# A change to a kernel

A Trainium2 kernel in Tile for eight cores. Each change is traced through the code before it is run; then its result is given, and at the end why.

## The inputs

From the reference program:

~~~python
kernel_name = 'mk_seq_postln_d1_jaxref_r8_bfee4a'
_drawn_inputs = setup_float32
def setup_float32(seed: int=0):
    np.random.seed(seed)
    _w = jnp.asarray
    def _L0_attn_setup():
        import jax, jax.numpy as jnp
        import numpy as np
        B, L, D, H = (2, 256, 128, 16)
        C = D // H
        SCALE = 1.0 / np.sqrt(D).astype(np.float32)
        key = jax.random.key(0)
        ks = jax.random.split(key, 5)
        return {'x': jax.random.normal(ks[0], (B, L, D), dtype=jnp.float32), 'w_qkv': jax.random.normal(ks[1], (3 * D, D), dtype=jnp.float32) * (1.0 / np.sqrt(D)), 'b_qkv': jax.random.normal(ks[2], (3 * D,), dtype=jnp.float32) * 0.02, 'w_o': jax.random.normal(ks[3], (D, D), dtype=jnp.float32) * (1.0 / np.sqrt(D)), 'b_o': jax.random.normal(ks[4], (D,), dtype=jnp.float32) * 0.02}
    _L0_attn_in = _L0_attn_setup()
    def _L0_ffn_setup():
        import jax, jax.numpy as jnp
        import numpy as np
        NUM_EXPERTS = 8
        N_EMBD = 128
        D_FF = 4 * N_EMBD
        B, S = (4, 256)
        key = jax.random.key(0)
        ks = jax.random.split(key, 6)
        x = jax.random.normal(ks[0], (B, S, N_EMBD), dtype=jnp.float32)
        gate_w = jax.random.normal(ks[1], (N_EMBD, NUM_EXPERTS), dtype=jnp.float32) * 0.02
        w1 = jax.random.normal(ks[2], (NUM_EXPERTS, N_EMBD, D_FF), dtype=jnp.float32) * 0.02
        b1 = jnp.zeros((NUM_EXPERTS, D_FF), dtype=jnp.float32)
        w2 = jax.random.normal(ks[3], (NUM_EXPERTS, D_FF, N_EMBD), dtype=jnp.float32) * 0.02
        b2 = jnp.zeros((NUM_EXPERTS, N_EMBD), dtype=jnp.float32)
        return {'x': x, 'gate_w': gate_w, 'w1': w1, 'b1': b1, 'w2': w2, 'b2': b2}
    _L0_ffn_in = _L0_ffn_setup()
    _d = {'L0_attn_x': _L0_attn_in['x'], 'L0_attn_w_qkv': _L0_attn_in['w_qkv'], 'L0_attn_b_qkv': _L0_attn_in['b_qkv'], 'L0_attn_w_o': _L0_attn_in['w_o'], 'L0_attn_b_o': _L0_attn_in['b_o'], 'L0_ffn_gate_w': _L0_ffn_in['gate_w'], 'L0_ffn_w1': _L0_ffn_in['w1'], 'L0_ffn_b1': _L0_ffn_in['b1'], 'L0_ffn_w2': _L0_ffn_in['w2'], 'L0_ffn_b2': _L0_ffn_in['b2']}
    _x0 = _d['L0_attn_x']
    _d['L0_attn_x'] = jax.random.normal(jax.random.fold_in(jax.random.key(0), 1), (8, 512, 128), dtype=_x0.dtype)
    del _x0
    return _d
def setup_float32(seed=0):
    import zlib
    import numpy as np
    out = dict(_drawn_inputs(seed))
    spreads = {'L0_ffn_b1': (0.0, 0.8), 'L0_ffn_b2': (0.0, 0.477)}
    factors = {'L0_attn_b_qkv': 4.89,
     'L0_attn_b_o': 5.421,
     'L0_ffn_gate_w': 3.068,
     'L0_ffn_w1': 6.179,
     'L0_ffn_w2': 5.617}
    for name, (base, spread) in spreads.items():
        noise = np.random.default_rng([zlib.crc32(name.encode()), seed]).standard_normal(out[name].shape)
        drawn = base * np.exp(spread * noise) if base else spread * noise
        out[name] = jnp.asarray(drawn.astype(out[name].dtype))
    for name, factor in factors.items():
        out[name] = (out[name] * factor).astype(out[name].dtype)
    return out
def setup_inputs():
    return {k: jnp.asarray(v).astype(jnp.bfloat16) for k, v in setup_float32(0).items()}
~~~

## The kernel

This version passes the check below. Parts that the changes do not touch are left out, as marked.

~~~python
import numpy as np
import concourse.bass as bass
import concourse.tile as tile
from concourse import mybir
from concourse.libnrt import get_dma_mask_from_physical, PhysicalAddress, ArmIdentity
BF = mybir.dt.bfloat16
F16 = mybir.dt.float16
F32 = mybir.dt.float32
I32 = mybir.dt.int32
U32 = mybir.dt.uint32
AF = mybir.ActivationFunctionType
OP = mybir.AluOpType
AX = mybir.AxisListType
ET = mybir.EngineType
SCALE = float(1.0 / np.sqrt(128.0))
EPS = 1e-5
CAP = 96
NS = 3
SAFE = 36.0
def input_shard_spec():
    return {"L0_attn_x": (("core_a", "core_b", "hbm"), None, None)}
def phys_of(arm, logical):
    for k in range(128):
        a = ArmIdentity(arm.node_id_4 * 128 + k, n=512 if arm.node_id_4 else 128)
        if a.logical == logical:
            return k
    raise AssertionError
def kernel(tc, ins, outs):
    nc = tc.nc
    out = outs[0]
    x = ins["L0_attn_x"]
    wqkv, bqkv = ins["L0_attn_w_qkv"], ins["L0_attn_b_qkv"]
    wo, bo = ins["L0_attn_w_o"], ins["L0_attn_b_o"]
    gw, w1, b1, w2, b2 = (ins["L0_ffn_" + k] for k in ("gate_w", "w1", "b1", "w2", "b2"))
    ar = np.arange(128)
    cf = np.zeros((128, 3 * 128 + 4 + 8 + 8), np.float32)
    cf[:, 0:128] = np.eye(128)
    cf[:, 128:256] = ar[:, None] < ar[None, :]
    cf[:, 256:384] = (ar[:, None] // 8) == (ar[None, :] // 8)
    for i in range(4):
        cf[:, 384 + i] = ((ar // 8) % 4 == i)
    for e in range(8):
        cf[:, 388 + e] = ar + CAP * e
        cf[0, 396 + e] = CAP * e
    cf_d = nc.inline_tensor(cf, name="constf")
    from contextlib import ExitStack
    with ExitStack() as st:
        P1 = st.enter_context(tc.tile_pool(name="p1", bufs=1))
# ... lines 49 to 56 stand in the diff
        x_sb = T([128, 4, 128], BF, "x_sb")
        nc.sync.dma_start(out=x_sb[:], in_=x[0].rearrange("(p t) d -> p t d", p=128))
        wq_sb = T([128, 3, 128], BF, "wq_sb")
        nc.scalar.dma_start(out=wq_sb[:], in_=wqkv[:, :].rearrange("(t p) d -> p t d", p=128))
        bq_sb = T([128, 3], BF, "bq_sb")
        nc.sync.dma_start(out=bq_sb[:], in_=bqkv[:].rearrange("(t p) -> p t", p=128))
        cst = T([128, 404], F32, "cst")
        nc.sync.dma_start(out=cst[:], in_=cf_d[:, :])
        wo_sb = T([128, 128], BF, "wo_sb")
        nc.sync.dma_start(out=wo_sb[:], in_=wo[:, :])
        gw_sb = T([128, 8], BF, "gw_sb")
        nc.sync.dma_start(out=gw_sb[:], in_=gw[:, :])
        w1_sb = T([128, 8, 512], BF, "w1_sb")
        nc.sync.dma_start(out=w1_sb[:], in_=w1[:, :, :].rearrange("e p f -> p e f"))
        bo_sb = T([128, 1], BF, "bo_sb")
        nc.sync.dma_start(out=bo_sb[:], in_=bo[:].rearrange("(e o) -> e o", o=1))
        b1r = T([128, 8, 512], BF, "b1r")
        w2_sb = T([128, 8, 4, 128], BF, "w2_sb")
# ... lines 75 to 118 stand in the diff
                nc.tensor.transpose(ps[:, n * 128:(n + 1) * 128], s, idb[:])
            copy(dst, ps[:, 0:128 * len(srcs)])
        xT = T([128, 512], BF, "xT")
        wT = T([128, 384], BF, "wT")
# ... lines 123 to 142 stand in the diff
                sl = slice(mc * 128, (mc + 1) * 128)
                nc.tensor.matmul(psv[:, sl], lhsT=xT[:, sl], rhs=wT[:, 256:384], start=True, stop=True)
            for i in range(4):
                src = psv[:].rearrange("p (m j c) -> p m j c", m=4, j=4)[:, :, :, 8 * i:8 * i + 8]
                dst = vz[:, i].rearrange("p m (j c) -> p m j c", j=4)[:, :, :, 8 * i:8 * i + 8]
                nc.vector.tensor_copy(dst, src)
                if i < 3:
                    nc.vector.tensor_scalar(kTm[:, i + 1, :], kT[:], cst[:, 385 + i:386 + i], None, op0=OP.mult)
        WG = T([128, 136], BF, "WG")
        WGl = T([128, 8], BF, "WGl")
        XG = T([128, 136], BF, "XG")
        brow = T([128, 136], BF, "brow")
        csn = T([128, 8], F32, "csn")
        trib = T([128, 128], BF, "trib")
# ... lines 157 to 179 stand in the diff
            nc.tensor.matmul(psg[:, 0:8], lhsT=wo_sb[:], rhs=gw_sb[:], start=True, stop=True)
            nc.tensor.matmul(psg[:, 8:16], lhsT=onesb[:], rhs=gw_sb[:], start=True, stop=True)
            nc.vector.tensor_copy(WG[:, 128:136], psg[:, 0:8])
            nc.vector.tensor_tensor(WGl[:], psg[:, 0:8], WG[:, 128:136], op=OP.subtract)
            nc.vector.tensor_scalar(csn[:], psg[:, 8:16], -1.0, None, op0=OP.mult)
        def derived_b():
            psb = psM.tile([1, 136], F32, name="ps_br", tag="m")
            kw = dict(skip_group_check=True)
            nc.tensor.matmul(psb[:, 0:128], lhsT=bo_sb[:], rhs=idb[:], start=True, stop=False, **kw)
            nc.tensor.matmul(psb[:, 128:136], lhsT=bo_sb[:], rhs=gw_sb[:], start=False, stop=False, **kw)
            nc.tensor.matmul(psb[:, 128:136], lhsT=bq_sb[:, 2:3], rhs=WGl[:], start=False, stop=False, **kw)
            nc.tensor.matmul(psb[:], lhsT=bq_sb[:, 2:3], rhs=WG[:], start=False, stop=True, **kw)
            nc.vector.tensor_copy(brow[0:1, :], psb[:])
            nc.vector.tensor_tensor(brow[32:33, :], psb[:], brow[0:1, :], op=OP.subtract)
        def guard(n):
            ps = psM.tile([128, 512], F32, name="ps_bd", tag="m")
            nc.tensor.matmul(ps[:], lhsT=blkb[:], rhs=sq[:, n, :], start=True, stop=True)
            nc.vector.tensor_reduce(mm[:, n:n + 1], ps[:], axis=AX.X, op=OP.max)
# ... lines 198 to 206 stand in the diff
            ps = psM.tile([128, 512], F32, name="ps_w1", tag="m")
            nc.tensor.matmul(ps[:], lhsT=nones[:], rhs=w1_sb[:, e, :], start=True, stop=False)
            nc.tensor.matmul(ps[:], lhsT=onr128[:], rhs=b1r[:, e, :], start=False, stop=True)
            return ps
# ... lines 211 to 220 stand in the diff
        def qk(u):
            c, i, jp = u // 8, (u // 2) % 4, u % 2
            S = psS.tile([128, 2, 512], F32, name="S")
            for mc in range(4):
                for hh in range(2):
                    r = slice(32 * (2 * jp + hh), 32 * (2 * jp + hh) + 32)
                    nc.tensor.matmul(S[:, hh, mc * 128:(mc + 1) * 128], lhsT=kTm[r, i, mc * 128:(mc + 1) * 128],
                                     rhs=qT[r, c * 128:(c + 1) * 128], start=True, stop=True,
                                     tile_position=(32 * (2 * jp + hh), 0))
            pt = PP.tile([128, 2, 512], BF, name="pt")
            nc.scalar.activation(pt[:], S[:], AF.Exp, scale=SCALE)
            return pt
        def av(nd, i, pts):
            kw = dict(skip_group_check=True)
            if i == 0:
                for j in range(4):
                    r = slice(32 * j, 32 * j + 32)
                    nc.tensor.matmul(nd[r, 0:256], lhsT=z32[:, 0:32], rhs=z32[:, 0:256], start=True, stop=False,
                                     tile_position=(0, 32 * j), **kw)
            for mc in range(4):
                for dn in range(2):
                    for j in range(4):
                        r = slice(32 * j, 32 * j + 32)
                        nc.tensor.matmul(nd[r, dn * 128:(dn + 1) * 128],
                                         lhsT=onz[:, i, :] if dn else vz[:, i, mc, r],
                                         rhs=pts[j // 2][:, j % 2, mc * 128:(mc + 1) * 128], start=False, stop=False,
                                         tile_position=(0, 32 * j), **kw)
            if i == 3:
                for j in range(4):
                    r = slice(32 * j, 32 * j + 32)
                    nc.tensor.matmul(nd[r, 0:256], lhsT=z32[:, 0:32], rhs=z32[:, 0:256], start=False, stop=True,
                                     tile_position=(0, 32 * j), **kw)
        def norm(t, nd, fast):
            rc = PW.tile([128, 128], F32, name="rc")
            if fast:
                lg = PW.tile([128, 128], F32, name="lg")
                nc.scalar.activation(lg[:], nd[:, 128:256], AF.Ln)
                nc.scalar.activation(rc[:], lg[:], AF.Exp, scale=-1.0)
            else:
                nc.vector.reciprocal(rc[:], nd[:, 128:256])
            nc.vector.tensor_tensor(headsT[:, t * 128:(t + 1) * 128], nd[:, 0:128], rc[:], op=OP.mult)
        def z_mm(t, xt=None, ht=None):
            sl = slice(t * 128, (t + 1) * 128)
            xt = xT[:, sl] if xt is None else xt
            ht = headsT[:, sl] if ht is None else ht
            pz = psM.tile([128, 136], F32, name="ps_z", tag="m")
            kw = dict(skip_group_check=True)
            nc.tensor.matmul(pz[:], lhsT=xt, rhs=XG[:], start=True, stop=False, **kw)
            nc.tensor.matmul(pz[:], lhsT=onr[:], rhs=brow[:], start=False, stop=False, **kw)
            nc.tensor.matmul(pz[:, 128:136], lhsT=ht, rhs=WGl[:], start=False, stop=False, **kw)
            nc.tensor.matmul(pz[:], lhsT=ht, rhs=WG[:], start=False, stop=True, **kw)
            return pz
        def ln_stats(src):
            bs = PW.tile([128, 6], F32, name="bs")
            nc.vector.bn_stats(bs[:], src)
            mv = PW.tile([128, 2], F32, name="mv")
            nc.vector.bn_aggr(mv[:], bs[:])
            ve = PW.tile([128, 1], F32, name="ve")
            nc.vector.tensor_scalar(ve[:], mv[:, 1:2], EPS, None, op0=OP.add)
            rs = PW.tile([128, 1], F32, name="rs")
            nc.gpsimd.tensor_tensor(rs[:], ve[:], mhalf[:], op=OP.pow)
            return mv, rs
        def onehot(t, pz, mv):
            L = PW.tile([128, 8], F32, name="L")
            nc.vector.scalar_tensor_tensor(L[:], csn[:], mv[:, 0:1], pz[:, 128:136], op0=OP.mult, op1=OP.add)
            mx = PW.tile([128, 8], F32, name="mx")
            nc.vector.max(mx[:], L[:])
            ix = PW.tile([128, 8], U32, name="ix")
# ... lines 289 to 291 left out
            nc.vector.tensor_scalar(oh[:, t, :], iota8[:], ixf[:], None, op0=OP.is_equal)
            return L, mx
        def x1_out(t, pz, mv, rs, which):
            dst = x1b if which == 0 else x1
            nc.vector.tensor_scalar(dst[:, t, :], pz[:, 0:128], mv[:, 0:1], rs[:], op0=OP.subtract, op1=OP.mult)
        def prob_pow(L, mx, rs):
            Ls = PW.tile([128, 8], F32, name="Ls")
            nc.vector.tensor_scalar(Ls[:], L[:], mx[:, 0:1], rs[:], op0=OP.subtract, op1=OP.mult)
            ex = PW.tile([128, 8], F32, name="ex")
            nc.gpsimd.tensor_tensor(ex[:], ebase[:], Ls[:], op=OP.pow)
            return ex
        def prob_sum(t, ex):
            sm = PW.tile([128, 1], F32, name="sm")
            nc.vector.reduce_sum(sm[:], ex[:], axis=AX.X)
            nc.vector.reciprocal(pw_[:, t:t + 1], sm[:])
        def post_dve(t, pz):
            mv, rs = ln_stats(pz[:, 0:128])
            L, mx = onehot(t, pz, mv)
            x1_out(t, pz, mv, rs, 0)
            x1_out(t, pz, mv, rs, 1)
            return prob_pow(L, mx, rs)
        def rank_mm(t):
            pk = psM.tile([128, 8], F32, name="ps_k", tag="m")
            nc.tensor.matmul(pk[:], lhsT=onr[:], rhs=baser[:], start=True, stop=False)
            for tt in range(t):
                nc.tensor.matmul(pk[:], lhsT=onesb[:], rhs=oh[:, tt, :], start=False, stop=False)
            nc.tensor.matmul(pk[:], lhsT=trib[:], rhs=oh[:, t, :], start=False, stop=True)
            return pk
        def rank_dve(t, pk):
            jk = PW.tile([128, 8], F32, name="jk")
            pos = PW.tile([128, 1], F32, name="pos")
            nc.vector.scalar_tensor_tensor(jk[:], pk[:], 1.0, oh[:, t, :], op0=OP.mult, op1=OP.mult, accum_out=pos[:])
            nc.vector.tensor_scalar(perm[:, t, :], iosl[:], pos[:], None, op0=OP.is_equal)
            dp = PW.tile([128, 128], F16, name="dp")
            nc.vector.tensor_scalar(dp[:], id16[:], pos[:], None, op0=OP.mult)
            return dp
        def pos_bc(t, dp):
            pp = psM.tile([128, 128], F32, name="ps_p", tag="m")
# ... lines 330 to 337 stand in the diff
        def gather_mm(h):
            ps = psM.tile([128, H], F32, name="ps_g", tag="m")
            for t in range(NS):
                nc.tensor.matmul(ps[:], lhsT=x1b[:, t, :], rhs=perm[:, t, h * H:(h + 1) * H],
                                 start=(t == 0), stop=(t == NS - 1))
            return ps
        def gather_ev(h, ps):
            nc.vector.tensor_scalar(xs[:, h * H:(h + 1) * H], ps[:], 1.0, None, op0=OP.add)
        def overflow():
# ... lines 347 to 357 stand in the diff
            for k in range(2):
                e = 2 * e2 + k
                for c in range(4):
                    nc.tensor.matmul(S[:, k, c * CAP:(c + 1) * CAP], lhsT=w1p[:, e, c * 128:(c + 1) * 128],
                                     rhs=xs[:, e * CAP:(e + 1) * CAP], start=True, stop=True)
            nc.scalar.activation(hs[:, 2 * e2:2 * e2 + 2].rearrange("p a b c -> p a (b c)"), S[:, :, 0:4 * CAP], AF.Gelu)
        ysb = T([128, 8, 128], BF, "ysb")
        def ffn2_sparse_mm(ps, h, ks):
            for k in ks:
                e = 4 * h + k
                for c in range(4):
                    nc.tensor.matmul(ps[0:CAP, k, :], lhsT=hs[:, e, c, :], rhs=w2_sb[:, e, c, :],
                                     start=(c == 0), stop=(c == 3))
        def ffn2_sparse_ev(ps, h):
            nc.vector.tensor_tensor(ysb[0:CAP, 4 * h:4 * h + 4, :], ps[0:CAP], b2bc[0:CAP, 4 * h:4 * h + 4, :], op=OP.add)
        def combine_mm(t):
            ps = psN.tile([128, 128], F32, name="ps_cb", tag="nd")
            for e in range(8):
                nc.tensor.matmul(ps[:], lhsT=permT[0:CAP, e, t * 128:(t + 1) * 128], rhs=ysb[0:CAP, e, :],
                                 start=(e == 0), stop=(e == 7))
            return ps
        def combine_acc(t, ps):
            a = PW.tile([128, 128], F32, name="acc_s")
            nc.vector.scalar_tensor_tensor(a[:], ps[:], pw_[:, t:t + 1], x1[:, t, :], op0=OP.mult, op1=OP.add)
            return a
        def final_out(dst, a, mv, rs):
            nc.vector.tensor_scalar(dst, a[:], mv[:, 0:1], rs[:], op0=OP.subtract, op1=OP.mult)
        x1T = T([128, 128], BF, "x1T")
        def x1_transpose(t):
            ps = psM.tile([128, 128], BF, name="ps_xt", tag="m")
            nc.tensor.transpose(ps[:], x1b[:, t, :], idb[:])
            nc.vector.tensor_scalar(x1T[:], ps[:], 1.0, None, op0=OP.add)
        def ffn1_dense(e2):
            S = psS.tile([128, 2, 512], F32, name="S")
            for k in range(2):
                e = e2 * 2 + k
                for c in range(4):
                    nc.tensor.matmul(S[:, k, c * 128:(c + 1) * 128], lhsT=w1p[:, e, c * 128:(c + 1) * 128],
                                     rhs=x1T[:], start=True, stop=True)
            h = PP.tile([128, 2, 512], BF, name="pt")
            nc.scalar.activation(h[:], S[:], AF.Gelu)
            return h
        def dense_init(t):
            G = PW.tile([128, 8], F32, name="G")
            nc.vector.tensor_scalar(G[:], oh[:, t, :], pw_[:, t:t + 1], None, op0=OP.mult)
            psg = psM.tile([8, 128], F32, name="ps_gt", tag="m")
            nc.tensor.transpose(psg[:], G[:], cst[:, 0:128])
            GT = PW.tile([8, 128], BF, name="GT")
            nc.vector.tensor_copy(GT[:], psg[:])
            psb = psM.tile([128, 128], F32, name="ps_b", tag="m")
            nc.tensor.matmul(psb[:], lhsT=GT[:], rhs=b2_sb[:], start=True, stop=True)
# ... lines 409 to 425 stand in the diff
            xf = T([128, 128], BF, "xf")
            nc.vector.tensor_copy(xf[:], xT[:, bass.ds(t * 128, 128)])
            ph = psN.tile([128, 128], F32, name="ps_h", tag="nd")
            for j in range(4):
                for i in range(4):
                    r = slice(32 * j, 32 * j + 32)
                    d0 = 32 * j + 8 * i
                    S = psS.tile([128, 2, 512], F32, name="S")
                    nc.tensor.matmul(S[:, 0, :], lhsT=qf[r, :], rhs=kTm[r, i, :], start=True, stop=True,
                                     tile_position=(32 * j, 0))
                    m = PW.tile([128, 1], F32, name="em")
                    nc.vector.reduce_max(m[:], S[:, 0, :], axis=AX.X)
                    nm = PW.tile([128, 1], F32, name="enm")
                    nc.vector.tensor_scalar(nm[:], m[:], -SCALE, None, op0=OP.mult)
                    pe = PP.tile([128, 2, 512], BF, name="pt")
                    dn = PW.tile([128, 1], F32, name="edn")
                    nc.scalar.activation(pe[:, 0, :], S[:, 0, :], AF.Exp, bias=nm[:], scale=SCALE, accum_out=dn[:])
                    rd = PW.tile([128, 1], F32, name="erd")
                    nc.vector.reciprocal(rd[:], dn[:])
                    nc.vector.tensor_scalar(pe[:, 0, :], pe[:, 0, :], rd[:], None, op0=OP.mult)
                    pst = psM.tile([128, 512], BF, name="ps_et", tag="m")
                    for mc in range(4):
                        nc.tensor.transpose(pst[:, mc * 128:(mc + 1) * 128], pe[:, 0, mc * 128:(mc + 1) * 128], idb[:])
                    nc.vector.tensor_copy(pe[:, 1, :], pst[:])
                    for mc in range(4):
                        nc.tensor.matmul(ph[:, d0:d0 + 8], lhsT=pe[:, 1, mc * 128:(mc + 1) * 128],
                                         rhs=vz[:, i, mc, d0:d0 + 8], start=(mc == 0), stop=(mc == 3))
            hb = PW.tile([128, 128], BF, name="hb")
# ... lines 454 to 500 stand in the diff
                    dp[c] = rank_dve(c, pk)
                if c >= 0 and i == 2:
                    pos_bc(c, dp[c])
# ... lines 504 to 573 stand in the diff
~~~

## The check

Each version is built for the chip and then run in the instruction-level simulator with its race detector on. The run must end, and the outputs must be finite and agree with the reference within bounds. A version can fail by a data race, a semaphore race, a deadlock, NaN or inf, wrong values, a read of memory that it has not written, or a refusal by the build. The simulator fills memory that was never written with NaN and refuses most reads of bytes that still belong to an earlier tile. Tile gives a tile its slot at its first write; tiles of one tag take their slots in the order in which the code first writes them, while other ready work may be reordered; a deadlock over slots is found when the kernel is built.

## Change 1, to the kernel above

~~~diff
--- before.py
+++ after.py
@@ -49,8 +49,8 @@
         PW = st.enter_context(tc.tile_pool(name="pw", bufs=3))
         PP = st.enter_context(tc.tile_pool(name="pp", bufs=6))
         psS = st.enter_context(tc.tile_pool(name="psS", bufs=2, space=bass.MemoryType.PSUM))
-        psN = st.enter_context(tc.tile_pool(name="psN", bufs=2, space=bass.MemoryType.PSUM))
-        psM = st.enter_context(tc.tile_pool(name="psM", bufs=2, space=bass.MemoryType.PSUM))
+        psN = st.enter_context(tc.tile_pool(name="psN", bufs=1, space=bass.MemoryType.PSUM))
+        psM = st.enter_context(tc.tile_pool(name="psM", bufs=3, space=bass.MemoryType.PSUM))
         nc.scalar.preload_act_table_set("natural_log_exp_and_others")
         def T(shape, dt, name):
             return P1.tile(shape, dt, name=name)
@@ -75,44 +75,22 @@
         b2_sb = T([8, 128], BF, "b2_sb")
         b2bc = T([128, 8, 128], BF, "b2bc")
         iof = T([128, 128], F32, "iof")
-        nc.gpsimd.iota(iof[:], pattern=[[1, 128]], base=0, channel_multiplier=-1, allow_small_or_imprecise_dtypes=True)
         idb = T([128, 128], BF, "idb")
         z32 = T([128, 512], BF, "z32")
-        nc.vector.memset(z32[:], 0.0)
-        nc.vector.tensor_scalar(idb[:], iof[:], 0.0, None, op0=OP.is_equal)
         onz = T([128, 4, 32], BF, "onz")
-        nc.vector.memset(onz[:], 0.0)
-        for i in range(4):
-            nc.vector.memset(onz[:, i, 8 * i:8 * i + 8], 1.0)
         vz = T([128, 4, 4, 128], BF, "vz")
-        nc.gpsimd.memset(vz[:].rearrange("p a b c -> p (a b c)").bitcast(U32), 0)
-        nc.gpsimd.memset(b1r[:].rearrange("p a b -> p (a b)").bitcast(U32), 0)
-        nc.sync.dma_start(out=b1r[0:1], in_=b1[:, :].rearrange("(o e) f -> o e f", o=1))
-        nc.sync.dma_start(out=w2_sb[:], in_=w2[:, :, :].rearrange("e (c p) d -> p e c d", p=128))
-        nc.sync.dma_start(out=b2_sb[:], in_=b2[:, :])
-        nc.sync.dma_start(out=b2bc[:], in_=b2[:, :].rearrange("(o e) d -> o e d", o=1).broadcast_to([128, 8, 128]))
         nones = T([128, 128], BF, "nones")
-        nc.vector.memset(nones[:], -1.0 / 128)
         onr128 = T([128, 128], BF, "onr128")
-        nc.vector.memset(onr128[:], 0.0)
-        nc.vector.memset(onr128[0:1, :], 1.0 / 128)
         mhalf = T([128, 1], F32, "mhalf")
-        nc.vector.memset(mhalf[:], -0.5)
         ebase = T([128, 8], F32, "ebase")
-        nc.vector.memset(ebase[:], float(np.e))
         onesb = T([128, 128], BF, "onesb")
-        nc.vector.memset(onesb[:], 1.0)
         ones16 = T([128, 128], F16, "ones16")
-        nc.vector.memset(ones16[:], 1.0)
         onr = T([128, 128], BF, "onr")
-        nc.vector.memset(onr[:], 0.0)
-        nc.vector.memset(onr[0:1, :], 1.0)
-        nc.vector.memset(onr[32:33, :], 1.0)
         iota8 = T([128, 8], F32, "iota8")
-        nc.gpsimd.iota(iota8[:], pattern=[[1, 8]], base=0, channel_multiplier=0, allow_small_or_imprecise_dtypes=True)
         iosl = T([128, 8 * CAP], F16, "iosl")
-        nc.gpsimd.iota(iosl[:], pattern=[[1, 8 * CAP]], base=0, channel_multiplier=0, allow_small_or_imprecise_dtypes=True)
-        land = T([128, 8, 4, 128], BF, "land")
+        landA = T([128, 8, NS, 128], BF, "landA")
+        landB = T([128, 8, 128], BF, "landB")
+        bqf = T([128, 3], F32, "bqf")
         def transp(dst, srcs, copy):
             ps = psM.tile([128, 512], BF, name="ps_t", tag="m")
             for n, s in enumerate(srcs):
@@ -123,20 +101,46 @@
         qT = T([128, 512], BF, "qT")
         kT = T([128, 512], BF, "kT")
         kTm = T([128, 4, 512], BF, "kTm")
-        bqf = T([128, 3], F32, "bqf")
         def proj(k):
             ps = psM.tile([128, 512], F32, name="ps_q", tag="m")
             nc.tensor.matmul(ps[:], lhsT=wT[:, k * 128:(k + 1) * 128], rhs=xT[:], start=True, stop=True)
             return ps
-        with tc.manual_schedule(engines={ET.Activation, ET.PE, ET.DVE}):
-            nc.vector.tensor_copy(bqf[:], bq_sb[:])
+        with tc.manual_schedule(engines={ET.Activation, ET.PE, ET.DVE, ET.Pool}):
+            nc.gpsimd.iota(iof[:], pattern=[[1, 128]], base=0, channel_multiplier=-1, allow_small_or_imprecise_dtypes=True)
+            nc.vector.memset(z32[:], 0.0)
+            nc.vector.tensor_scalar(idb[:], iof[:], 0.0, None, op0=OP.is_equal)
+            warm = psS.tile([128, 2, 512], F32, name="S")
+            for k in range(8):
+                nc.tensor.matmul(warm[:, k % 2, :], lhsT=z32[:, 0:128], rhs=z32[:], start=True, stop=True)
+            nc.gpsimd.memset(vz[:].rearrange("p a b c -> p (a b c)").bitcast(U32), 0)
+            nc.gpsimd.tensor_copy(bqf[:], bq_sb[:])
+            nc.vector.memset(onz[:], 0.0)
+            for i in range(4):
+                nc.vector.memset(onz[:, i, 8 * i:8 * i + 8], 1.0)
+            nc.vector.memset(nones[:], -1.0 / 128)
+            nc.vector.memset(onr128[:], 0.0)
+            nc.vector.memset(onr128[0:1, :], 1.0 / 128)
+            nc.vector.memset(mhalf[:], -0.5)
+            nc.vector.memset(ebase[:], float(np.e))
+            nc.vector.memset(onesb[:], 1.0)
+            nc.vector.memset(ones16[:], 1.0)
+            nc.vector.memset(onr[:], 0.0)
+            nc.vector.memset(onr[0:1, :], 1.0)
+            nc.vector.memset(onr[32:33, :], 1.0)
             transp(xT[:], [x_sb[:, t, :] for t in range(4)], nc.vector.tensor_copy)
-            transp(wT[:], [wq_sb[:, t, :] for t in range(3)], nc.scalar.copy)
+            transp(wT[:, 128:256], [wq_sb[:, 1, :]], nc.scalar.copy)
+            transp(wT[:, 0:128], [wq_sb[:, 0, :]], nc.scalar.copy)
             psk = proj(1)
             psq = proj(0)
+            nc.vector.tensor_scalar(kTm[:, 0, :], psk[:], bqf[:, 1:2], cst[:, 384:385], op0=OP.add, op1=OP.mult)
             nc.scalar.activation(qT[:], psq[:], AF.Identity, bias=bqf[:, 0:1])
             nc.scalar.activation(kT[:], psk[:], AF.Identity, bias=bqf[:, 1:2])
-            nc.vector.tensor_scalar(kTm[:, 0, :], psk[:], bqf[:, 1:2], cst[:, 384:385], op0=OP.add, op1=OP.mult)
+            transp(wT[:, 256:384], [wq_sb[:, 2, :]], nc.vector.tensor_copy)
+            nc.gpsimd.memset(b1r[:].rearrange("p a b -> p (a b)").bitcast(U32), 0)
+        nc.sync.dma_start(out=w2_sb[:], in_=w2[:, :, :].rearrange("e (c p) d -> p e c d", p=128))
+        nc.sync.dma_start(out=b2_sb[:], in_=b2[:, :])
+        nc.sync.dma_start(out=b2bc[:], in_=b2[:, :].rearrange("(o e) d -> o e d", o=1).broadcast_to([128, 8, 128]))
+        nc.sync.dma_start(out=b1r[0:1], in_=b1[:, :].rearrange("(o e) f -> o e f", o=1))
         def v_proj():
             psv = psM.tile([128, 512], F32, name="ps_v", tag="m")
             for mc in range(4):
@@ -157,23 +161,28 @@
         blkb = T([128, 128], BF, "blkb")
         id16 = T([128, 128], F16, "id16")
         baser = T([128, 8], BF, "baser")
-        flag = T([1, 1], I32, "flag")
-        fb = T([1, 1], F32, "fb")
+        flag = T([128, 1], I32, "flag")
+        fmask = T([128, 64], U32, "fmask")
+        yoX = T([128, 4, 128], BF, "yoX")
+        fb = T([128, 1], F32, "fb")
         w1p = T([128, 8, 512], BF, "w1p")
         sq = T([128, 2, 512], BF, "sq")
         mm = T([128, 2], F32, "mm")
-        bd = T([128, 1], BF, "bd")
+        bd = T([128, 1], F32, "bd")
         def pool_consts():
+            nc.gpsimd.tensor_copy(blkb[:], cst[:, 256:384])
+            nc.gpsimd.tensor_tensor(sq[:, 0, :], qT[:], qT[:], op=OP.mult)
+            nc.gpsimd.tensor_tensor(sq[:, 1, :], kT[:], kT[:], op=OP.mult)
+            nc.gpsimd.memset(brow[:], 0.0)
             nc.gpsimd.tensor_scalar(XG[:, 0:128], cst[:, 0:128], 2.0, None, op0=OP.mult)
             nc.gpsimd.tensor_scalar(XG[:, 128:136], gw_sb[:], 2.0, None, op0=OP.mult)
-            nc.gpsimd.memset(brow[:], 0.0)
+            nc.gpsimd.iota(iota8[:], pattern=[[1, 8]], base=0, channel_multiplier=0, allow_small_or_imprecise_dtypes=True)
+            nc.gpsimd.iota(iosl[:], pattern=[[1, 8 * CAP]], base=0, channel_multiplier=0, allow_small_or_imprecise_dtypes=True)
             nc.gpsimd.tensor_copy(trib[:], cst[:, 128:256])
             nc.gpsimd.tensor_copy(baser[:], cst[:, 396:404])
             nc.gpsimd.tensor_copy(id16[:], cst[:, 0:128])
-            nc.gpsimd.tensor_copy(blkb[:], cst[:, 256:384])
-            nc.gpsimd.tensor_tensor(sq[:, 0, :], qT[:], qT[:], op=OP.mult)
-            nc.gpsimd.tensor_tensor(sq[:, 1, :], kT[:], kT[:], op=OP.mult)
-            nc.gpsimd.memset(land[:].rearrange("p a b c -> p (a b c)").bitcast(U32), 0)
+            nc.gpsimd.memset(landA[:].rearrange("p a b c -> p (a b c)").bitcast(U32), 0)
+            nc.gpsimd.memset(landB[:].rearrange("p a b -> p (a b)").bitcast(U32), 0)
         def derived_a():
             transp(WG[:, 0:128], [wo_sb[:]], nc.vector.tensor_copy)
             psg = psM.tile([128, 16], F32, name="ps_wg", tag="m")
@@ -198,9 +207,11 @@
             if n == 1:
                 nc.vector.tensor_tensor(bd[:], mm[:, 0:1], mm[:, 1:2], op=OP.mult)
         def guard_flag():
-            ps2 = psM.tile([1, 128], F32, name="ps_bd2", tag="m")
-            nc.tensor.matmul(ps2[:], lhsT=bd[:], rhs=idb[:], start=True, stop=True)
-            bm = T([1, 1], F32, "bm")
+            db = T([128, 128], BF, "db")
+            nc.vector.tensor_scalar(db[:], idb[:], bd[:], None, op0=OP.mult)
+            ps2 = psM.tile([128, 128], F32, name="ps_bd2", tag="m")
+            nc.tensor.matmul(ps2[:], lhsT=onesb[:], rhs=db[:], start=True, stop=True)
+            bm = T([128, 1], F32, "bm")
             nc.vector.tensor_reduce(bm[:], ps2[:], axis=AX.X, op=OP.max)
             nc.vector.tensor_scalar(fb[:], bm[:], (SAFE / SCALE) ** 2, None, op0=OP.is_gt)
         def fold_mm(e):
@@ -211,10 +222,10 @@
         def fold_add(e, ps):
             nc.vector.tensor_tensor(w1p[:, e, :], ps[:], w1_sb[:, e, :], op=OP.add)
         headsT = T([128, 512], BF, "headsT")
-        x1 = T([128, 4, 128], F32, "x1")
-        x1b = T([128, 4, 128], BF, "x1b")
-        pw_ = T([128, 4], F32, "pw_")
-        oh = T([128, 4, 8], BF, "oh")
+        x1 = T([128, 5, 128], F32, "x1")
+        x1b = T([128, 5, 128], BF, "x1b")
+        pw_ = T([128, 5], F32, "pw_")
+        oh = T([128, 5, 8], BF, "oh")
         yo = T([128, 4, 128], BF, "yo")
         perm = T([128, NS, 8 * CAP], BF, "perm")
         posT = T([128, NS * 128], F16, "posT")
@@ -330,8 +341,9 @@
             nc.tensor.matmul(pp[:], lhsT=ones16[:], rhs=dp[:], start=True, stop=True)
             sl = slice(t * 128, (t + 1) * 128)
             nc.vector.tensor_copy(posT[:, sl], pp[:])
-            for e in range(8):
-                nc.gpsimd.tensor_scalar(permT[0:CAP, e, sl], posT[0:CAP, sl], cst[0:CAP, 388 + e:389 + e], None, op0=OP.is_equal)
+        def build_permT(es):
+            for e in es:
+                nc.vector.tensor_scalar(permT[0:CAP, e, :], posT[0:CAP, :], cst[0:CAP, 388 + e:389 + e], None, op0=OP.is_equal)
         xs = T([128, 8 * CAP], BF, "xs")
         permT = T([128, 8, NS * 128], BF, "permT")
         H = 4 * CAP
@@ -347,11 +359,12 @@
             ps = psM.tile([128, 8], F32, name="ps_c", tag="m")
             for t in range(NS):
                 nc.tensor.matmul(ps[:], lhsT=onesb[:], rhs=oh[:, t, :], start=(t == 0), stop=(t == NS - 1))
-            cm = T([1, 1], F32, "cm")
-            nc.vector.tensor_reduce(cm[:], ps[0:1, :], axis=AX.X, op=OP.max)
-            f2 = T([1, 1], F32, "f2")
-            nc.vector.tensor_scalar(f2[:], cm[:], float(CAP), fb[:], op0=OP.is_gt, op1=OP.max)
-            nc.vector.tensor_copy(flag[:], f2[:])
+            cm = T([128, 1], F32, "cm")
+            nc.vector.tensor_reduce(cm[:], ps[:], axis=AX.X, op=OP.max)
+            nc.vector.tensor_scalar(flag[:], cm[:], float(CAP), fb[:], op0=OP.is_gt, op1=OP.max)
+            nc.vector.tensor_copy(fmask[:], flag[:].broadcast_to([128, 64]))
+        def pick(t):
+            nc.vector.copy_predicated(yo[:, t, :].bitcast(U32), fmask[:], yoX[:, t, :].bitcast(U32))
         hs = T([128, 8, 4, CAP], BF, "hs")
         def ffn1_sparse(e2):
             S = psS.tile([128, 2, 512], F32, name="S")
@@ -409,17 +422,19 @@
             acc = PW.tile([128, 128], F32, name="acc")
             nc.vector.tensor_tensor(acc[:], psb[:], x1[:, t, :], op=OP.add)
             return G, acc
-        def ffn2_dense_mm(e, h):
-            psy = psM.tile([128, 128], F32, name="ps_y", tag="m")
-            for c in range(4):
-                nc.tensor.matmul(psy[:], lhsT=h[:, e % 2, c * 128:(c + 1) * 128], rhs=w2_sb[:, e, c, :],
-                                 start=(c == 0), stop=(c == 3))
+        def ffn2_dense_mm(e2, h):
+            psy = psM.tile([128, 2, 128], F32, name="ps_y", tag="m")
+            for k in range(2):
+                for c in range(4):
+                    nc.tensor.matmul(psy[:, k, :], lhsT=h[:, k, c * 128:(c + 1) * 128], rhs=w2_sb[:, 2 * e2 + k, c, :],
+                                     start=(c == 0), stop=(c == 3))
             return psy
-        def ffn2_dense_acc(e, psy, G, acc):
-            nc.vector.scalar_tensor_tensor(acc[:], psy[:], G[:, e:e + 1], acc[:], op0=OP.mult, op1=OP.add)
+        def ffn2_dense_acc(e2, psy, G, acc):
+            for k in range(2):
+                e = 2 * e2 + k
+                nc.vector.scalar_tensor_tensor(acc[:], psy[:, k, :], G[:, e:e + 1], acc[:], op0=OP.mult, op1=OP.add)
         def ffn2_dense(e2, h, G, acc):
-            for e in (2 * e2, 2 * e2 + 1):
-                ffn2_dense_acc(e, ffn2_dense_mm(e, h), G, acc)
+            ffn2_dense_acc(e2, ffn2_dense_mm(e2, h), G, acc)
         def exact_tile(t):
             qf = T([128, 128], BF, "qf")
             nc.vector.tensor_copy(qf[:], qT[:, bass.ds(t * 128, 128)])
@@ -454,47 +469,68 @@
             nc.vector.tensor_copy(hb[:], ph[:])
             hf = T([128, 128], BF, "hf")
             transp(hf[:], [hb[:]], nc.vector.tensor_copy)
-            prob_sum(3, post_dve(3, z_mm(3, xf[:], hf[:])))
-            x1_transpose(3)
-            G, acc = dense_init(3)
+            prob_sum(4, post_dve(4, z_mm(4, xf[:], hf[:])))
+            x1_transpose(4)
+            G, acc = dense_init(4)
             for e2 in range(4):
                 ffn2_dense(e2, ffn1_dense(e2), G, acc)
             yt = T([128, 128], BF, "yt")
             final_out(yt[:], acc, *ln_stats(acc[:]))
-            nc.vector.tensor_copy(yo[:, bass.ds(t, 1), :].rearrange("p o d -> p (o d)"), yt[:])
+            nc.vector.tensor_copy(yoX[:, bass.ds(t, 1), :].rearrange("p o d -> p (o d)"), yt[:])
         def exact_all():
             with tc.For_i(0, 4, 1) as t:
                 exact_tile(t)
-        with tc.manual_schedule(engines={ET.Activation, ET.PE, ET.DVE}):
+        cc_cm = tc.collective(replica_groups=[list(range(8))], shared_outs=[landA[:], landB[:]], sems=2)
+        def send(cc, land, src, sem, first):
+            for arm in tc.SwitchCoreId([ET.Pool], n=128):
+                rank = arm.logical % 8
+                base = arm.logical - rank
+                root = phys_of(arm, base)
+                if rank != 0:
+                    pa = PhysicalAddress.from_phys(root)
+                    cc.remote_dma(land[:, rank], src, remote_sem=sem, pid=pa.pnc, routing_id=pa.rid,
+                                  dma_engine_mask=get_dma_mask_from_physical(int(arm) % 128, root))
+                else:
+                    if first:
+                        cc.wait_entry_barrier(synchronizes=[landA[:], landB[:]])
+                    inc = 0
+                    for r in range(1, 8):
+                        inc += bin(get_dma_mask_from_physical(phys_of(arm, base + r), int(arm) % 128)).count("1")
+                    cc.wait_inc(sem, inc, acquire=[land[:]])
+        with tc.manual_schedule(engines={ET.Activation, ET.PE, ET.DVE, ET.Pool}):
             pts = {0: qk(0), 1: qk(1)}
+            pool_consts()
+            cc = cc_cm.__enter__()
             v_proj()
-            pool_consts()
             nds, ex, dp = {}, {}, {}
-            def attn_slot(P):
-                c, i = P // 4, P % 4
+            def attn_qk(P):
                 for u in (2 * P + 2, 2 * P + 3):
                     if u < 32:
                         pts[u] = qk(u)
+            def attn_av(P):
+                c, i = P // 4, P % 4
                 if i == 0:
                     nds[c] = psN.tile([128, 512], F32, name="nd", tag="nd")
                 av(nds[c], i, (pts.pop(2 * P), pts.pop(2 * P + 1)))
+            folds = {2: 0, 3: 1, 5: 2, 6: 3, 7: 4, 9: 5, 10: 6, 11: 7}
+            for P in range(15):
+                attn_qk(P)
+                attn_av(P)
+                c, i = P // 4 - 1, P % 4
                 if i == 3:
-                    norm(c, nds[c], c == 3)
-            folds = {1: 0, 2: 1, 3: 2, 5: 3, 6: 4, 7: 5, 10: 6, 11: 7}
-            for P in range(15):
-                attn_slot(P)
-                c, i = P // 4 - 1, P % 4
-                fp = None
+                    norm(P // 4, nds[P // 4], False)
                 if P == 0:
                     derived_a()
                 if P == 1:
                     derived_b()
-                if P in (8, 9):
-                    guard(P - 8)
-                if P == 12:
+                    guard(0)
+                if P == 2:
+                    guard(1)
+                if P == 3:
                     guard_flag()
                 if c >= 0 and i == 0:
                     ex[c] = post_dve(c, z_mm(c))
+                fp = None
                 if c >= 0 and i == 1:
                     pk = rank_mm(c)
                     fp = fold_mm(folds[P]) if P in folds else None
@@ -504,70 +540,65 @@
                     prob_sum(c, ex[c])
                 if P in folds:
                     fold_add(folds[P], fp or fold_mm(folds[P]))
-            g0 = gather_mm(0)
-            gather_ev(0, g0)
-            overflow()
-            attn_slot(15)
-            g1 = gather_mm(1)
+                if P == 14:
+                    overflow()
+                    gather_ev(0, gather_mm(0))
+            attn_av(15)
+            rv = nc.values_load(flag[0:1, 0:1], min_val=0, max_val=1, skip_runtime_bounds_check_because="0 or 1 by is_gt")
+            with tc.If(rv > 0):
+                exact_all()
+            norm(3, nds[3], True)
             pz = z_mm(3)
-            gather_ev(1, g1)
+            build_permT(range(0, 2))
             ffn1_sparse(0)
             ffn1_sparse(1)
             mv, rs = ln_stats(pz[:, 0:128])
             L, mx = onehot(3, pz, mv)
+            g1 = gather_mm(1)
             x1_out(3, pz, mv, rs, 0)
             x1_transpose(3)
+            gather_ev(1, g1)
             x1_out(3, pz, mv, rs, 1)
             ex3 = prob_pow(L, mx, rs)
             ffn1_sparse(2)
             ffn1_sparse(3)
-            ys = [psN.tile([128, 4, 128], F32, name="ps_ys", tag="nd") for _ in range(1)]
-            ffn2_sparse_mm(ys[0], 0, (0, 1))
+            build_permT(range(2, 8))
+            ys0 = psM.tile([128, 4, 128], F32, name="ps_ys", tag="m")
+            ffn2_sparse_mm(ys0, 0, (0, 1))
             hd = [ffn1_dense(0)]
             prob_sum(3, ex3)
+            hd.append(ffn1_dense(1))
+            ffn2_sparse_mm(ys0, 0, (2, 3))
+            ffn2_sparse_ev(ys0, 0)
             G3, acc3 = dense_init(3)
-            hd.append(ffn1_dense(1))
-            ffn2_sparse_mm(ys[0], 0, (2, 3))
-            ffn2_sparse_ev(ys[0], 0)
             hd.append(ffn1_dense(2))
+            ys1 = psM.tile([128, 4, 128], F32, name="ps_ys", tag="m")
+            ffn2_sparse_mm(ys1, 1, (0, 1))
+            hd.append(ffn1_dense(3))
+            ffn2_sparse_mm(ys1, 1, (2, 3))
+            ffn2_sparse_ev(ys1, 1)
             ffn2_dense(0, hd[0], G3, acc3)
-            hd.append(ffn1_dense(3))
-            ys.append(psN.tile([128, 4, 128], F32, name="ps_ys", tag="nd"))
-            ffn2_sparse_mm(ys[1], 1, (0, 1, 2, 3))
-            ffn2_sparse_ev(ys[1], 1)
+            a0 = combine_acc(0, combine_mm(0))
+            f0 = ln_stats(a0[:])
             ffn2_dense(1, hd[1], G3, acc3)
-            cb = combine_mm(0)
-            a0 = combine_acc(0, cb)
-            ffn2_dense(2, hd[2], G3, acc3)
-            f0 = ln_stats(a0[:])
             a1 = combine_acc(1, combine_mm(1))
             f1 = ln_stats(a1[:])
             final_out(yo[:, 0, :], a0, *f0)
+            ffn2_dense(2, hd[2], G3, acc3)
             a2 = combine_acc(2, combine_mm(2))
             f2 = ln_stats(a2[:])
             final_out(yo[:, 1, :], a1, *f1)
             ffn2_dense(3, hd[3], G3, acc3)
             f3 = ln_stats(acc3[:])
             final_out(yo[:, 2, :], a2, *f2)
+            for t in range(NS):
+                pick(t)
+            send(cc, landA, yo[:, 0:NS, :], cc.sems[0], True)
             final_out(yo[:, 3, :], acc3, *f3)
-        rv = nc.values_load(flag[0:1, 0:1], min_val=0, max_val=1)
-        with tc.If(rv > 0):
-            exact_all()
-        with tc.collective(replica_groups=[list(range(8))], shared_outs=[land[:]], sems=1) as cc:
-            (recv,) = cc.sems
-            for arm in tc.SwitchCoreId([ET.Pool], n=128):
-                rank = arm.logical % 8
-                base = arm.logical - rank
-                root = phys_of(arm, base)
-                if rank != 0:
-                    pa = PhysicalAddress.from_phys(root)
-                    cc.remote_dma(land[:, rank], yo[:], remote_sem=recv, pid=pa.pnc, routing_id=pa.rid,
-                                  dma_engine_mask=get_dma_mask_from_physical(int(arm) % 128, root))
-                else:
-                    cc.wait_entry_barrier(synchronizes=[land[:]])
-                    inc = 0
-                    for r in range(1, 8):
-                        inc += bin(get_dma_mask_from_physical(phys_of(arm, base + r), int(arm) % 128)).count("1")
-                    cc.wait_inc(recv, inc, acquire=[land[:]])
-        nc.sync.dma_start(out=out[0].rearrange("(p t) d -> p t d", p=128), in_=yo[:])
-        nc.sync.dma_start(out=out[1:8].rearrange("r (p t) d -> p r t d", p=128), in_=land[:, 1:8])
+            pick(3)
+            send(cc, landB, yo[:, 3, :], cc.sems[1], False)
+            cc_cm.__exit__(None, None, None)
+        ov = out[:, :, :].rearrange("r (p t) d -> p r t d", p=128)
+        nc.sync.dma_start(out=ov[:, 0], in_=yo[:])
+        nc.sync.dma_start(out=ov[:, 1:8, 0:NS], in_=landA[:, 1:8])
+        nc.scalar.dma_start(out=ov[:, 1:8, NS], in_=landB[:, 1:8])
~~~

### Trace

1. The diff, in order.
 - Pools: `psN` goes from 2 to 1 slot and `psM` from 2 to 3.
 - Constants: memsets and iotas move into a manual schedule that now includes Pool. `land` splits into `landA` and `landB`.
 - Prologue: eight warm matmuls on an `S` tile, `wT` transposed in three pieces, and `bqf` copied on Pool.
 - Guard: `flag`, `fb`, `bm` and `cm` become [128,1]; `bd` becomes F32; `fmask` and `yoX` are new.
 - `x1`, `x1b`, `pw_` and `oh` gain a fifth index.
 - `permT` is built on DVE by `build_permT`.
 - `overflow` writes `flag` and `fmask`; `pick` is new.
 - `ffn2_dense` handles two experts per PSUM tile.
 - `exact_tile` uses index 4 and writes `yoX`.
 - The main schedule moves `tc.If(rv > 0)` to just after `attn_av(15)`. The send is split over two semaphores.

2. PSUM space. `S` is [128,2,512] F32, which is 4096 bytes or 2 banks; two slots take 4 banks. `psN` takes 1 and `psM` takes 3. The total is 8, and the Trainium skill gives 8 banks of 2 KiB per partition. It fits. The largest `psM` tiles, [128,512] F32 and `ps_ys` [128,4,128] F32, are 2048 bytes each, one bank.

3. SBUF growth. `landA` is 8*3*128*2 = 6144 bytes and `landB` is 2048, together the old 8192. `yoX` adds 1024, `x1` 512, `x1b` 256, `fmask` 256, `db` 256. This is small, so no sum is needed.

4. Prologue on `psM` with three slots. `transp(xT)`, two `wT` transposes, `psk`, `psq`, then `transp(wT[:, 256:384])`. The `xT` and `wT` tiles are released by their copies, written earlier. The last transpose needs a third slot beside `psk` and `psq`. No cycle. `proj(1)` reads `wT[:, 128:256]` and `proj(0)` reads `wT[:, 0:128]`, both written before. `v_proj` reads 256:384, written by the third piece. `warm` is written by matmuls with `start=True` and never read; its source `z32` is set first.

5. Guard values. `db` is `idb` scaled per partition by `bd`; ones times `db` puts `bd[j]` in column j of every row, so the maximum is the same on all partitions. `sq` and `blkb` come from `pool_consts()`, written before the loop, so `guard(0)` at P=1 has its operands. `fb` is written at P=3 and read by `overflow` at P=14. `flag` is I32 and receives 0 or 1; `fmask` copies it over 64 columns, and 64 U32 words are the 128 BF values of one `yo` row. The shapes agree.

6. Index 4. `z_mm(4, xf[:], hf[:])` forms `slice(512, 640)` but uses the passed operands. `post_dve(4, ...)`, `x1_transpose(4)` and `dense_init(4)` index arrays of size 5. This is in bounds.

7. `psN` with one slot, tag `nd`. The first writes in code order are `nds[0]` at P=0, `nds[1]` at P=4, `nds[2]` at P=8, `nds[3]` at P=12, then `ps_h` in `exact_tile`, then three `ps_cb`. At P=3, `norm(P // 4, nds[P // 4], False)` reads `nds[0]` before P=4 opens `nds[1]`. P=7 and P=11 do the same for `nds[1]` and `nds[2]`. The three early turnovers close.

8. Fourth turnover. The loop is `range(15)`, so P=15 is outside it. The order is `attn_av(15)`, then `rv = nc.values_load(...)`, then `with tc.If(rv > 0): exact_all()`, and only then `norm(3, nds[3], True)`. Does `exact_all` need the slot that `nds[3]` still holds? Inside `exact_tile` stands `ph = psN.tile([128, 128], F32, name="ps_h", tag="nd")`, first written by the PE matmul `nc.tensor.matmul(ph[:, d0:d0 + 8], ...)`. The pool has one slot for that tag, so `ph` needs `nds[3]` released.

9. Can the release come earlier? A tile's release depends on all its accessors, and the last accessors of `nds[3]` are in `norm(3, ...)`: the `AF.Ln` activation on `nd[:, 128:256]` and the DVE multiply by `nd[:, 0:128]`. Both stand after the If. The region is `tc.manual_schedule(engines={ET.Activation, ET.PE, ET.DVE, ET.Pool})`, so the engines involved follow the written order. The If is also one scheduling unit, and its body uses ACT and DVE: `AF.Exp` and `reduce_max` precede the `ph` matmul, and outside instructions cannot be interleaved. Thus `ph` waits for `norm(3)`, and `norm(3)` waits for the If that contains `ph`. A zero flag at run time does not help, since slots are assigned at build. With two slots `nds[2]` would already be free, but this version has one. The earlier code also placed the If after every `nd` tile had been consumed. The cycle is certain.

10. Other slots inside the If. `psM` at that point holds nothing live: `gather_ev(0, gather_mm(0))` evacuated its tile, and ranks and folds are consumed. `psS` has `S` tiles already read by the Exp of `qk(31)`. `pt` has six slots, and the last two are consumed by `attn_av(15)`. No second cycle is seen.

11. The tail on `psM`. `pz`, `g1` and `ps_xt` fill three slots; `x1_transpose(3)`, `gather_ev(1, g1)` and the second `x1_out` release them before `ys0`. `ys0` is evacuated before `dense_init(3)` uses two. `ys1` is evacuated before `ffn2_dense(0)`. This closes.

12. `pick(t)` reads `yoX` through `copy_predicated`. Who writes `yoX` when the flag is 0? The only printed write is in `exact_tile`, under the If, and no memset appears. That is a possible read of unwritten memory, at run time only, and it depends on how masked-off elements are treated.

13. Sends. The roots' entry barrier is waited once, under `first`; `landA` uses `cc.sems[0]` and `landB` `cc.sems[1]`, each with its own increment sum, so a late `landB` write cannot meet the `landA` wait. Each send follows its `pick` calls. No fault is found.

14. Weighing. The slot cycle of steps 8 and 9 holds on every schedule and is met while the kernel is built. The `yoX` read could appear only in the simulator, later. The forecast is a deadlock over the single `nd` slot.

Verdict before the run: it deadlocks (chance of passing: 5 in 100).

### Result

The version deadlocked.

~~~text
concourse.bass_interp.DeadlockException: Deadlock detected!
Tile ps_h_1414 (needed by I-1397, BassTileConditionalBlock from kernel.py::548) is waiting for a slot of tag 'nd' of pool 'psN' (bufs=1); all of that tag's slots are held by nd_1151.
If the tiles on a line above must be live at the same time, raise bufs= for their tag or give some of them another tag.
Core 0, ins I-1918, InstActivation from kernel.py::268 deadlocked waiting for instruction I-1397, BassTileConditionalBlock from kernel.py::548 to start in instruction I-1918
Core 0, ins I-1919, InstActivation from kernel.py::269 deadlocked waiting for instruction I-1918, InstActivation from kernel.py::268 to complete in instruction I-1919
Core 0, ins I-1920, InstTensorTensor from kernel.py::272 deadlocked waiting for instruction I-1918, InstActivation from kernel.py::268 to complete in instruction I-1920
Core 0, ins I-1920, InstTensorTensor from kernel.py::272 deadlocked waiting for instruction I-1919, InstActivation from kernel.py::269 to complete in instruction I-1920
Core 0, ins I-1920, InstTensorTensor from kernel.py::272 deadlocked waiting for instruction I-1397, BassTileConditionalBlock from kernel.py::548 to start in instruction I-1920
Core 0, ins I-1922, InstMatmult from kernel.py::279 deadlocked waiting for instruction I-1895, InstMatmult from kernel.py::429 to start in instruction I-1922
Core 0, ins I-1922, InstMatmult from kernel.py::279 deadlocked waiting for instruction I-1397, BassTileConditionalBlock from kernel.py::548 to start in instruction I-1922
Core 0, ins I-1923, InstMatmult from kernel.py::280 deadlocked waiting for instruction I-1895, InstMatmult from kernel.py::429 to start in instruction I-1923
Core 0, ins I-1923, InstMatmult from kernel.py::280 deadlocked waiting for instruction I-1922, InstMatmult from kernel.py::279 to start in instruction I-1923
Core 0, ins I-1924, InstMatmult from kernel.py::28
~~~

## Trying a fix

Steps 8 and 9 found this fault: `ps_h_1414`, needed by conditional block I-1397, waits for the slot held by `nd_1151`, which is `nds[3]`, while I-1918 to I-1920 are `norm(3, ...)` waiting behind the block. Moving `norm(3, ...)` ahead keeps the single `psN` slot.

~~~diff
--- before.py
+++ after.py
@@ -545,8 +545,8 @@
                     gather_ev(0, gather_mm(0))
             attn_av(15)
+            norm(3, nds[3], True)
             rv = nc.values_load(flag[0:1, 0:1], min_val=0, max_val=1, skip_runtime_bounds_check_because="0 or 1 by is_gt")
             with tc.If(rv > 0):
                 exact_all()
-            norm(3, nds[3], True)
             pz = z_mm(3)
             build_permT(range(0, 2))
~~~

`norm(3, ...)` needs only `attn_av(15)`, so it frees `nds[3]` before the If asks for `ph`. Each later `nd` tile is consumed before the next is written. No tile or byte is added, and `psM` holds nothing live there. The remaining risks are `pick` reading `yoX` with a zero flag and the conditional inside the open collective, neither of which the build reached. A pass is likelier than not. Chance of passing: 76 in 100.

The patched version read memory that it had not written, or went out of bounds.

~~~text
concourse.bass_interp.WorkerFailure: Worker process crashed during simulation: 1 (exit code 1), 2 (exit code 1), 3 (exit code 1), 4 (exit code 1), 5 (exit code 1), 6 (exit code 1), 7 (exit code 1), 8 (exit code 1)
Worker 1 raised RuntimeError: Attempt to read data for sbuf tensor yoX_225 (id: 51) accessed memory that's uninitialized
(The other workers' errors are in this exception's `raised`, and on stderr.)
~~~

### A second try, on top of the first

The first cause was right: the deadlock is gone, and the fault of step 12, which it hid, now shows. All eight workers crashed; only worker 1's error is printed, a read of `yoX_225` that is uninitialized. `pick(t)` reads `yoX[:, t, :]` through `copy_predicated` on every run, for `t` from 0 to 3, whatever `fmask` holds. The only write of `yoX` is the `tensor_copy` in `exact_tile`, under `tc.If(rv > 0)`, so a zero flag leaves it unwritten. The change set this off by sending the exact result through `yoX` instead of into `yo`. A repair has to write all 4 * 128 columns on 128 partitions before the If. `pool_consts()` runs there and already zeroes `landA` and `landB` in the same form. Of the printed tiles that `exact_tile` writes, only `yoX` is read after the If without an unconditional write.

~~~diff
--- before.py
+++ after.py
@@ -184,4 +184,5 @@
             nc.gpsimd.memset(landA[:].rearrange("p a b c -> p (a b c)").bitcast(U32), 0)
             nc.gpsimd.memset(landB[:].rearrange("p a b -> p (a b)").bitcast(U32), 0)
+            nc.gpsimd.memset(yoX[:].rearrange("p a b -> p (a b)").bitcast(U32), 0)
         def derived_a():
             transp(WG[:, 0:128], [wo_sb[:]], nc.vector.tensor_copy)
~~~

The memset covers 512 BF values, or 256 U32 words, on each partition, which is all that four calls of `pick` read. Tile orders it before the write under the If and before `pick`. It takes no memory and adds one Pool instruction that depends on nothing later, so no cycle can form. The simulation had reached `pick`; only the final tile, the two sends and the output DMAs stay untested, and their receive counts are the main risk. Chance of passing: 86 in 100.

The patched version passed the check.

The run confirms both edits together; the patched version was not run on a chip. Moving `norm` cures the deadlock and gives up only its place after the If. The memset quiets the check: a zero mask keeps `yo`, and a set flag rewrites all of `yoX`. Any Pool place before the If would do. "Only the final tile, the two sends and the output DMAs stay untested" is false: the flag was zero at least on the worker whose error is printed, so `exact_all` did not run there either, and the pass says nothing of that path on such a core. "A repair has to write all 4 * 128 columns on 128 partitions before the If" is too strict: a write in an `Else` of that If would also leave `yoX` written on both paths.

## Why change 1 failed

Slots: a block is scheduled as one unit, so it cannot start while a tile that it needs waits for a slot whose last readers are written after the block; in a manual schedule, those readers that are on a listed engine which the block also uses in turn wait for the block. The message and the code order give this rule. Before the change the If stood after every reader of an `nd` tile, and `psN` had two slots.

Unwritten memory: a tile whose only write stands under a runtime condition is unwritten when the condition is false, and the check refuses most later reads of it. `copy_predicated` counts as reading its data operand even where the mask selects nothing; the second run shows this, since a set flag would have filled all four indices. Before the change the exact result went straight into `yo`, which the normal path writes anyway, so no tile was read that only the If had written.

On a chip. The build stops while the instructions are being ordered, so no program exists and nothing reaches a chip.

The trace in hindsight. Steps 8 and 9 decided the first result. Step 12's doubt about `yoX` was borne out by the check once the slot cycle was gone, as step 14 placed it: in the simulator, later.

Step 4 overstates one point: the last transpose does not need a third slot, because the readers of `psk` and `psq` are written before it and would free one. Its finding of no cycle stands.

Step 9's remark on two slots was not run. The move of `norm` passed the build without the memset, but no run tested the memset alone.

To carry over. When a pool's `bufs` is lowered and a conditional block is moved in a manually ordered region, list each tag first written inside the block and check that the block finds enough slots of that tag that are free or held by tiles whose last readers are written before the block. Then list each tile that the block writes and later code reads, and check that the bytes read are also written when the block is skipped, or that the read is skipped too.
